# A change to a kernel

A Trainium2 kernel in raw Bass. Each change is traced through the code before it is run; then its result is given, and at the end why.

## The inputs

From the reference program:

~~~python
kernel_name = 'mk_macaron_d1_jaxref_r8_c68d62'
_drawn_inputs = setup_inputs
def setup_inputs(seed: int=0):
    np.random.seed(seed)
    _w = jnp.asarray
    def _L0_attn_setup():
        import jax, jax.numpy as jnp
        import numpy as np
        SHIFTS = (-32, -16, -4, -1, 1, 4, 16, 32)
        LN_EPS = 1e-05
        key = jax.random.key(seed)
        k_x, k_g, k_v, k_gm, k_bt = jax.random.split(key, 5)
        B, L, D = (4, 512, 128)
        n = len(SHIFTS) + 1
        scale = 1.0 / np.sqrt(D)
        x = jax.random.normal(k_x, (B, L, D), dtype=jnp.float32)
        gate_W = jax.random.normal(k_g, (n * D, D), dtype=jnp.float32) * scale
        value_W = jax.random.normal(k_v, (D, D), dtype=jnp.float32) * scale
        gamma = jnp.ones((D,), dtype=jnp.float32)
        beta = jnp.zeros((D,), dtype=jnp.float32)
        return {'x': x, 'gate_W': gate_W, 'value_W': value_W, 'gamma': gamma, 'beta': beta}
    _L0_attn_in = _L0_attn_setup()
    def _L0_ffn_setup():
        import jax, jax.numpy as jnp
        import numpy as np
        HIDDEN = 128
        NUM_EXPERTS = 8
        TOP_K = 2
        key = jax.random.key(seed)
        k_x, k_r, k_w1, k_w2 = jax.random.split(key, 4)
        x = jax.random.normal(k_x, (4, 256, HIDDEN), dtype=jnp.float32)
        router_w = jax.random.normal(k_r, (NUM_EXPERTS, HIDDEN), dtype=jnp.float32) * HIDDEN ** (-0.5)
        w1 = jax.random.normal(k_w1, (NUM_EXPERTS, HIDDEN, 2 * HIDDEN), dtype=jnp.float32) * HIDDEN ** (-0.5)
        w2 = jax.random.normal(k_w2, (NUM_EXPERTS, 2 * HIDDEN, HIDDEN), dtype=jnp.float32) * (2 * HIDDEN) ** (-0.5)
        return {'x': x, 'router_w': router_w, 'w1': w1, 'w2': w2}
    _L0_ffn_in = _L0_ffn_setup()
    _d = {'L0_attn_x': _L0_attn_in['x'], 'L0_attn_gate_W': _L0_attn_in['gate_W'], 'L0_attn_value_W': _L0_attn_in['value_W'], 'L0_attn_gamma': _L0_attn_in['gamma'], 'L0_attn_beta': _L0_attn_in['beta'], 'L0_ffn_router_w': _L0_ffn_in['router_w'], 'L0_ffn_w1': _L0_ffn_in['w1'], 'L0_ffn_w2': _L0_ffn_in['w2']}
    _x0 = _d['L0_attn_x']
    _d['L0_attn_x'] = jax.random.normal(jax.random.fold_in(jax.random.key(seed), 1), (4, 1024, 128), dtype=_x0.dtype)
    del _x0
    return _d
def setup_inputs(seed=0):
    import zlib
    import numpy as np
    out = dict(_drawn_inputs(seed))
    spreads = {'L0_attn_gamma': (1.0, 0.2), 'L0_attn_beta': (0.0, 0.1)}
    factors = {}
    for name, (base, spread) in spreads.items():
        noise = np.random.default_rng([zlib.crc32(name.encode()), seed]).standard_normal(out[name].shape)
        drawn = base * np.exp(spread * noise) if base else spread * noise
        out[name] = jnp.asarray(drawn.astype(out[name].dtype))
    for name, factor in factors.items():
        out[name] = (out[name] * factor).astype(out[name].dtype)
    return out
~~~

## The kernel

This version passes the check below. Parts that the changes do not touch are left out, as marked.

~~~python
from contextlib import ExitStack
import concourse.bass as bass
from concourse import mybir
F32 = mybir.dt.float32
I32 = mybir.dt.int32
U32 = mybir.dt.uint32
ALU = mybir.AluOpType
ACT = mybir.ActivationFunctionType
AX_X = mybir.AxisListType.X
P = 128
# ... lines 11 to 16 stand in the diff
    FH = FF // P
    NS = len(SHIFTS)
    U = NS + 1
    HALO = max(SHIFTS)
    TPS = SEQ // P
    HALF = SEQ // 2
    HT = TPS // 2
    TOPK = 2
    TILES = TOPK * TPS + E - 1
    PAIRS = (TILES + 1) // 2
    NSEG = 2 * BATCH
    NG = NSEG * PAIRS
    CHUNKS = 4
    CT = 2 * PAIRS // CHUNKS
    NU, NTB, NY, NTH = 3, 2, 4, 4
    GROUPS = 4
# ... lines 33 to 48 stand in the diff
        return 2 if pair % PAIRS < PAIRS - 1 or TILES % 2 == 0 else 1
    x_tiles = x_in.rearrange("b s d -> (b s) d").rearrange("(n p) d -> p n d", p=P)
    out_tiles = out.rearrange("b s d -> (b s) d").rearrange("(n p) d -> p n d", p=P)
    rows = TILES * P
    xs = [nc.dram_tensor(f"xs{k}", (rows, D), F32, kind="Internal").ap() for k in range(2)]
    ys = [nc.dram_tensor(f"ys{k}", (rows, D), F32, kind="Internal").ap() for k in range(2)]
    xs_tiles = [a.rearrange("(n p) d -> p n d", p=P) for a in xs]
    ys_tiles = [a.rearrange("(n p) d -> p n d", p=P) for a in ys]
    with ExitStack() as ctx:
        def sb(name, shape, dt=F32):
            return ctx.enter_context(nc.sbuf_tensor(name, shape, dt))
        def psum(name, shape):
            return ctx.enter_context(nc.psum_tensor(name, shape, F32))
        def sem(name):
            return ctx.enter_context(nc.semaphore(name))
# ... lines 64 to 66 left out
        mixT = sb("mixT", [P, U, P])
        rt_raw = sb("rt_raw", [E, D])
# ... lines 69 to 74 left out
        zeros = sb("zeros", [P, 4 * P])
# ... lines 76 to 79 left out
        xn = sb("xn", [P, 2, TPS, D])
        xnT = sb("xnT", [P, 2, HALF])
        xn2 = sb("xn2", [P, TPS, D])
        xm = sb("xm", [P, 2, HALF])
        xg = sb("xg", [P, 2, 2 * PAIRS, D])
# ... lines 85 to 87 left out
        y = sb("y", [P, NY, 2, D])
        g = sb("g", [P, TOPK, TPS, D])
        th = sb("th", [P, NTH, SEQ])
        prod = sb("prod", [P, 2, SEQ])
        acc = sb("acc", [P, SEQ])
        v_pad = sb("v_pad", [P, SEQ + 2 * HALO])
        o_mix = sb("o_mix", [P, TPS, D])
# ... lines 95 to 103 stand in the diff
        m_cnt = sb("m_cnt", [P, E, TPS])
        incl = sb("incl", [P, E, TPS])
        full = sb("full", [P, E, TPS])
        need = sb("need", [P, 3, E])
        place = sb("place", [P, E, TPS])
        where = sb("where", [P, TOPK, E, TPS])
        slot_f = sb("slot_f", [P, TOPK, TPS])
        slot = sb("slot", [P, RING, TOPK, TPS], U32)
# ... lines 112 to 118 stand in the diff
        ps_t = psum("ps_t", [P, NTB, 512])
        ps_r = psum("ps_r", [P, 512])
        logits = ps_r[:, 0:TPS * E].rearrange("p (j e) -> p j e", e=E)
        ranks = ps_r[:, 64:128].rearrange("p (e j) -> p e j", e=E)
# ... lines 123 to 129 stand in the diff
        s_hturn, s_hread = sem("h_turned"), sem("h_copied")
        s_down, s_yread = sem("down_done"), sem("y_copied")
        s_ystore = [sem(f"y_stored_{r}") for r in range(NY)]
        s_xg = [[sem(f"rows_in_{k}_{c}") for c in range(CHUNKS)] for k in range(2)]
        s_scat = [sem(f"rows_scattered_{k}") for k in range(2)]
        s_gath = [sem(f"rows_gathered_{k}") for k in range(GROUPS)]
        s_link = sem("dve_link")
        s_xn, s_lgt, s_gap, s_tanh = sem("xn_ready"), sem("logits_ready"), sem("gap_ready"), sem("tanh_ready")
# ... lines 138 to 216 stand in the diff
                sp.wait_ge(s_scat[n % 2], 16 * TOPK * TPS * (n // 2 + 1))
                if n >= 2:
                    sp.wait_ge(s_turned, turn_at["x", (n - 1) * PAIRS - 1] + 1)
                for c in range(CHUNKS):
                    w = slice(c * CT, min((c + 1) * CT, TILES))
                    sp.dma_start(xg[:, n % 2, w, :], xs_tiles[n % 2][:, w, :]).then_inc(s_xg[n % 2][c], 16)
            def store_y(G):
                n, q = divmod(G, PAIRS)
                if n >= 2 and q == 0:
                    for k in range(GROUPS):
                        sp.wait_ge(s_gath[k], 16 * TOPK * TG * (n - 1))
                sp.wait_ge(s_yread, G + 1)
                t = tiles_of(G)
                sp.dma_start(ys_tiles[n % 2][:, 2 * q:2 * q + t, :], y[:, G % NY, 0:t, :]).then_inc(s_ystore[G % NY], 16)
            def store_out(n):
                for k in range(GROUPS):
                    sp.wait_ge(s_comb, n * GROUPS + k + 1)
# ... lines 234 to 244 stand in the diff
            sp.wait_ge(s_out, 16 * GROUPS * BATCH)
        @block.tensor
        def _(pe):
            held = {}
            def turn_bank(key):
                n = turn_at[key]
# ... lines 251 to 253 left out
            def product_bank(key):
                n = product_at[key]
                if n >= NU:
                    pe.wait_ge(s_uread, n - NU + 1)
                return ps_u[:, n % NU, :]
            def turn_rows(G):
                n, q = divmod(G, PAIRS)
# ... lines 261 to 267 stand in the diff
                    i = pe.transpose(bank[:, t * P:(t + 1) * P], xg[:, n % 2, 2 * q + t, :], ident[:])
                i.then_inc(s_turned, 1)
            def up(G):
                pe.wait_ge(s_tevac, turn_at["x", G] + 1)
                if G == 0:
                    pe.wait_ge(s_w, 16 * (1 + FH))
                bank = product_bank(("up", G))
                for t in range(tiles_of(G)):
                    i = pe.matmul(bank[:, t * FF:(t + 1) * FF], xT[:, G % 2, t * P:(t + 1) * P],
                                  wts[:, bass.ds(held[G][t], 1), 0:FF], start=True, stop=True)
                i.then_inc(s_u, 1)
            def turn_h(G):
                pe.wait_ge(s_uread, product_at["up", G] + 1)
# ... lines 281 to 286 left out
            def down(G):
# ... lines 288 to 297 left out
            def turn_norm(n):
                for k in range(2):
                    pe.wait_ge(s_xn, 2 * n + k + 1)
                    bank = turn_bank(("route", n, k))
                    for j in range(HT):
                        i = pe.transpose(bank[:, j * P:(j + 1) * P], xn[:, n % 2, k * HT + j, :], ident[:])
                    i.then_inc(s_turned, 1)
            def router(n):
                if n:
                    pe.wait_ge(s_slot, n)
                for k in range(2):
                    pe.wait_ge(s_tevac, turn_at["route", n, k] + 1)
                    for j in range(HT):
                        i = pe.matmul(logits[:, k * HT + j, :], xnT[:, k, j * P:(j + 1) * P], rtT[:], start=True, stop=True)
                i.then_inc(s_lgt, 1)
            def rank(n):
                pe.wait_ge(s_cnt, n + 1)
                m = m_cnt[:].rearrange("p e j -> p (e j)")
                pe.matmul(ranks, later[:], m, start=True, stop=True)
                pe.matmul(totals, ones[:], m, start=True, stop=True).then_inc(s_rank, 1)
            def turn_mix_weights(r):
                if r == 0:
                    pe.wait_ge(s_mixw, 32)
                bank = turn_bank(("mixw", r))
                for k, u in enumerate(MIXW_ROUNDS[r]):
                    i = pe.transpose(bank[:, k * P:(k + 1) * P], mix_raw[:, u, :], ident[:])
                i.then_inc(s_turned, 1)
            def turn_norm2(s):
                for k in range(2):
                    pe.wait_ge(s_xn2, 2 * s + k + 1)
                    bank = turn_bank(("norm2", s, k))
                    for j in range(HT):
                        i = pe.transpose(bank[:, j * P:(j + 1) * P], xn2[:, k * HT + j, :], ident[:])
                    i.then_inc(s_turned, 1)
            def mix_unit(s, i):
                u, k = divmod(i, 2)
                pe.wait_ge(s_tevac, turn_at["norm2", s, k] + 1)
                bank = product_bank(("mix", s, i))
                pe.matmul(bank, mixT[:, u, :], xm[:, k, :], start=True, stop=True).then_inc(s_u, 1)
            def turn_mixed(s):
                pe.wait_ge(s_mixed, s + 1)
                for k in range(2):
                    bank = turn_bank(("mixed", s, k))
                    for j in range(HT):
                        c = (k * HT + j) * P
                        i = pe.transpose(bank[:, j * P:(j + 1) * P], acc[:, c:c + P], ident[:])
                    i.then_inc(s_turned, 1)
# ... lines 345 to 379 stand in the diff
                act.wait_ge(s_turned, turn_at[key] + 1)
                act.activation(dst, bank, ACT.Copy).then_inc(s_tevac, 1)
            def bank_of(key):
                return ps_t[:, turn_at[key] % NTB, :]
            def copy_rows(G):
                key, w = ("x", G), tiles_of(G) * P
                if G >= 2:
                    act.wait_ge(s_u, product_at["up", G - 2] + 1)
                copy_turned(key, xT[:, G % 2, 0:w], bank_of(key)[:, 0:w])
            def gelu(G):
                n, w = product_at["up", G], tiles_of(G)
                act.wait_ge(s_u, n + 1)
                if G >= 2:
                    act.wait_ge(s_hturn, G - 1)
                act.activation(h[:, G % 2, 0:w, :], ps_u[:, n % NU, 0:w * FF], ACT.Gelu).then_inc(s_uread, 1)
            def copy_y(G):
                w = tiles_of(G)
                act.wait_ge(s_down, G + 1)
                if G >= NY:
                    act.wait_ge(s_ystore[G % NY], 16 * (G // NY))
                act.activation(y[:, G % NY, 0:w, :], ps_d[:, 0:w * D], ACT.Copy).then_inc(s_yread, 1)
            def copy_norm(n):
                for k in range(2):
                    if n and k == 0:
                        act.wait_ge(s_lgt, n)
                    copy_turned(("route", n, k), xnT[:, k, :], bank_of(("route", n, k)))
            def gap_tanh(n):
                act.wait_ge(s_gap, n + 1)
                act.activation(top[:, 5, :], top[:, 4, :], ACT.Tanh, scale=0.5).then_inc(s_tanh, 1)
            def copy_norm2(s):
                for k in range(2):
                    if s and k == 0:
                        act.wait_ge(s_u, product_at["mix", s - 1, 2 * U - 1] + 1)
                    copy_turned(("norm2", s, k), xm[:, k, :], bank_of(("norm2", s, k)))
            def copy_mixed(s):
                for k in range(2):
                    if s and k == 0:
                        act.wait_ge(s_omix, s)
                    copy_turned(("mixed", s, k), o_mix[:, k * HT:(k + 1) * HT, :], bank_of(("mixed", s, k)))
            def unit(s, i):
# ... lines 420 to 433 left out
                used = NS * s + u - 1 - NTH
                if used >= 0 and k == 0:
                    act.wait_ge(s_gate, used + 1)
# ... lines 437 to 469 stand in the diff
            def link(t):
                nonlocal links
                links += 1
                t.then_inc(s_link, 1)
                dve.wait_ge(s_link, links)
            def copy_h(G):
                w = tiles_of(G)
                dve.wait_ge(s_hturn, G + 1)
                if G >= 2:
                    dve.wait_ge(s_down, G - 1)
                dve.tensor_copy(hT[:, G % 2, 0:w, :, :], ps_h[:, 0:w, :, :]).then_inc(s_hread, 1)
            def norm_stats(w, src, eps):
                for j in range(TPS):
                    t = dve.bn_stats(stats[:, w, j, :], src[:, j, :])
                link(t)
# ... lines 485 to 493 stand in the diff
                    if j % HT == HT - 1:
                        t.then_inc(ready, 1)
            def norm(n):
                b = seq_of(n)
                if n < BATCH:
                    dve.wait_ge(s_x[b], 16)
# ... lines 500 to 506 stand in the diff
                v1, r1, v2, r2, gap = (top[:, k, :] for k in range(5))
                k1, lg2, k2 = (pick[:, k, :, :] for k in range(3))
                s1, s2 = (chosen[:, k, :, :].rearrange("p e j -> p j e") for k in range(TOPK))
                by_e = order[:].unsqueeze(1).broadcast_to([P, TPS, E])
                dve.wait_ge(s_lgt, n + 1)
                link(dve.tensor_reduce(v1, logits, AX_X, ALU.max))
                link(dve.tensor_tensor(k1, logits, spread_e(v1), ALU.is_equal))
                link(dve.tensor_tensor(k1, k1, by_e, ALU.mult))
                link(dve.tensor_reduce(r1, k1, AX_X, ALU.max))
                link(dve.tensor_tensor(s1, k1, spread_e(r1), ALU.is_equal))
                link(dve.scalar_tensor_tensor(lg2, s1, BELOW_ALL, logits, ALU.mult, ALU.add))
# ... lines 518 to 525 left out
                dve.tensor_tensor(m_cnt[:], chosen[:, 0, :, :], chosen[:, 1, :, :], ALU.add).then_inc(s_cnt, 1)
            def places(n):
# ... lines 528 to 531 left out
                last = incl[:, :, TPS - 1:TPS].broadcast_to([P, E, TPS])
                link(dve.tensor_tensor(full[:], last, bounds[:].unsqueeze(1).broadcast_to([P, E, TPS]), ALU.is_gt))
                link(dve.tensor_reduce(tiles_, full[:], AX_X, ALU.add))
                link(dve.tensor_tensor_scan(ends, ones[:, 0:E], tiles_, 0.0, ALU.mult, ALU.add))
                link(dve.tensor_tensor(rows_, ends, tiles_, ALU.subtract))
                link(dve.scalar_tensor_tensor(place[:], rows_.unsqueeze(2).broadcast_to([P, E, TPS]), float(P), incl[:],
                                              ALU.mult, ALU.add))
                link(dve.tensor_tensor(place[:], place[:], ranks, ALU.add))
                link(dve.tensor_tensor(where[:], chosen[:], place[:].unsqueeze(1).broadcast_to([P, TOPK, E, TPS]), ALU.mult))
                link(dve.tensor_reduce(slot_f[:], where[:].rearrange("p k e j -> p k j e"), AX_X, ALU.add))
                dve.tensor_copy(slot[:, n % RING, :, :], slot_f[:]).then_inc(s_slot, 1)
# ... lines 543 to 551 stand in the diff
            def combine(n, k):
                dve.wait_ge(s_gath[k], 16 * TOPK * TG * (n + 1))
                for a in range(TOPK):
                    for j in range(k * TG, (k + 1) * TG):
                        xt = x_res[:, seq_of(n) * TPS + j, :]
                        t = dve.scalar_tensor_tensor(xt, g[:, a, j, :], wk[:, n % RING, a, j:j + 1], xt, ALU.mult, ALU.add)
                    if a == 0:
                        link(t)
                t.then_inc(s_comb, 1)
            def norm2(s):
                dve.wait_ge(s_comb, GROUPS * (s + 1))
# ... lines 563 to 569 stand in the diff
                    dve.wait_ge(s_turned, turn_at["mixed", s - 1, 1] + 1)
                vs = v_pad[:, HALO + SHIFTS[u - 1]:HALO + SHIFTS[u - 1] + SEQ]
                t = th[:, (NS * s + u - 1) % NTH, :]
                to = acc[:] if u == 1 else prod[:, u % 2, :]
                dve.scalar_tensor_tensor(to, t, 1.0, vs, ALU.add, ALU.mult).then_inc(s_gate, 1)
                if u > 1:
                    dve.wait_ge(s_gate, NS * s + u)
                    t = dve.tensor_tensor(acc[:], acc[:], prod[:, u % 2, :], ALU.add)
                    if u < NS:
                        link(t)
                    else:
                        t.then_inc(s_mixed, 1)
            def out_stats(s):
                dve.wait_ge(s_tevac, turn_at["mixed", s, 1] + 1)
                norm_stats(2, o_mix, 4 * LN_EPS)
            def out_add(s):
                for j in range(TPS):
                    t = dve.scalar_tensor_tensor(z_mix[:, j, :], o_mix[:, j, :], mv[:, 2, j, 0:1], gamma_b[:],
                                                 ALU.subtract, ALU.mult)
# ... lines 589 to 595 stand in the diff
                t.then_inc(s_omix, 1)
                dve.wait_ge(s_omix, s + 1)
            dve.memset(zeros[:], 0.0).then_inc(s_zeros, 1)
            for e in range(E):
                dve.memset(order[:, e:e + 1], float(E - e))
                dve.memset(bounds[:, e:e + 1], float(P * e))
            for i in range(2 * PAIRS):
                dve.memset(tile_no[:, i:i + 1], float(i))
            dve.memset(carry[:, :, 1:], 1.0)
# ... lines 605 to 636 stand in the diff
        def _(pool):
# ... lines 638 to 644 stand in the diff
                for j in range(TPS):
                    for k in range(TOPK):
                        pool.indirect_dma_start(
                            out=xs[n % 2], out_offset=bass.IndirectOffsetOnAxis(ap=slot[:, n % RING, k, j:j + 1], axis=0),
                            in_=xn[:, n % 2, j, :], in_offset=None).then_inc(s_scat[n % 2], 16)
            def gather(n):
                for r in range(NY):
                    pool.wait_ge(s_ystore[r], 16 * (n + 1) * (PAIRS // NY))
                for c in range(GROUPS):
                    if n:
                        pool.wait_ge(s_comb, (n - 1) * GROUPS + c + 1)
                    for j in range(c * TG, (c + 1) * TG):
                        for k in range(TOPK):
                            pool.indirect_dma_start(
# ... lines 659 to 665 stand in the diff
            pool.affine_select(out=later[:], in_=later[:], compare_op=ALU.is_ge, fill=0.0,
# ... lines 667 to 691 stand in the diff
    import concourse.bacc as _bacc
    from concourse import mybir as _mybir
    from concourse.bass_utils import run_bass_kernel_spmd as _run
    nc = _bacc.Bacc("TRN2", target_bir_lowering=False, num_devices=1)
    arrays, args = {}, []
    for name in _INS:
        a = _np.ascontiguousarray(inputs[name])
        arrays[f"in_{name}_dram"] = a
        args.append(nc.dram_tensor(f"in_{name}_dram", a.shape, _mybir.dt.from_np(a.dtype), kind="ExternalInput").ap())
    shape = arrays["in_L0_attn_x_dram"].shape
    args.append(nc.dram_tensor("out_0_dram", shape, _mybir.dt.float32, kind="ExternalOutput").ap())
# ... lines 703 to 705 left out
~~~

## The check

Each version is built for the chip and then run in the instruction-level simulator with its race detector on. The run must end, and the outputs must be finite and agree with the reference within bounds. A version can fail by a data race, a semaphore race, a deadlock, NaN or inf, wrong values, a read of memory that it has not written, or a refusal by the build. The simulator fills memory that was never written with NaN and refuses most reads of bytes that still belong to an earlier tile.

## Change 1, to the kernel above

~~~diff
--- before.py
+++ after.py
@@ -11,6 +11,7 @@
 SHIFTS = (0, -32, -16, -4, -1, 1, 4, 16, 32)
 LN_EPS = 1e-05
 BELOW_ALL = -3.0e38
+GUESS = float(0x5F3759DF)
 def macaron_program(nc, x_in, gate_W, value_W, gamma, beta, router_w, w1, w2, out):
     BATCH, SEQ, D = x_in.shape
     E, _, FF = w1.shape
@@ -33,16 +34,37 @@
     TG = TPS // GROUPS
     RING = 4
     assert D == P and FH == 2 and TPS == E == 8 and PAIRS % CHUNKS == 0 and PAIRS % NY == 0
-    TURN_STEP, NORM2_STEP, TURN2_STEP, OSTAT_STEP, OADD_STEP = 0, 0, 1, 1, 2
-    UNITS_AT = {2: 3, 3: 3, 4: 3, 5: 3, 6: 2, 7: 2, 8: 2, 9: 2}
-    GATES_AT = {4: (1,), 5: (2,), 6: (3,), 7: (4,), 8: (5,), 9: (6, 7), 10: (8,), 11: (9,)}
-    COMBINE_AT = {7: (0, 1), 8: (2, 3)}
+    COMBINE_AT = {4: (0,), 5: (1,), 7: (2,), 8: (3,)}
+    NORM2_STEP, TURN2_STEP = 8, 9
+    UNITS_FIRST = {9: 2, 10: 2, 11: 4}
+    UNITS_THEN = {0: 2, 1: 2, 2: 2, 3: 2, 4: 2, 5: 2}
+    GATES_FIRST = {11: (1,)}
+    GATES_THEN = {0: (2,), 1: (3,), 2: (4,), 3: (5,), 4: (6,), 5: (7,), 6: (8,), 7: (9,)}
+    TURN_STEP, OSTAT_STEP, OADD_STEP = 8, 8, 9
     MIXW_ROUNDS = (range(0, 4), range(4, 8), range(8, U))
     MIXW_AT = {4: 0, 5: 1, 6: 2}
-    def route_step(n):
-        return 3 if n >= 3 else 0
-    def units_before(q):
-        return sum(c for s, c in UNITS_AT.items() if s < q)
+    ROUTE_AT = [{}, {}, {}, {}]
+    for n in range(2, NSEG):
+        for k in range(4):
+            ROUTE_AT[k][(n - 2, k) if n < BATCH else ((n - 2, 10), (n - 2, 11), (n - 1, 0), (n - 1, 2))[k]] = n
+    MOVES = [("to", 0), ("to", 1), ("to", 2), ("from", 0), ("to", 3), ("from", 1)]
+    for n in range(BATCH, NSEG):
+        MOVES += [("from", n - 2), ("to", n)]
+    MOVES += [("from", NSEG - 2), ("from", NSEG - 1)]
+    def units_at(n, q):
+        if 0 <= n - 2 < BATCH and q in UNITS_THEN:
+            before = sum(UNITS_FIRST.values()) + sum(c for k, c in UNITS_THEN.items() if k < q)
+            return n - 2, range(before, before + UNITS_THEN[q])
+        if 0 <= n - 1 < BATCH and q in UNITS_FIRST:
+            before = sum(c for k, c in UNITS_FIRST.items() if k < q)
+            return n - 1, range(before, before + UNITS_FIRST[q])
+        return 0, range(0)
+    def gates_at(n, q):
+        if 0 <= n - 2 < BATCH and q in GATES_THEN:
+            return n - 2, GATES_THEN[q]
+        if 0 <= n - 1 < BATCH and q in GATES_FIRST:
+            return n - 1, GATES_FIRST[q]
+        return 0, ()
     def seq_of(n):
         return n % BATCH
     def tiles_of(pair):
@@ -95,9 +117,9 @@
         z_mix = sb("z_mix", [P, TPS, D])
         stats = sb("stats", [P, 3, TPS, 6])
         mv = sb("mv", [P, 3, TPS, 2])
-        veps = sb("veps", [P, 3, TPS])
+        veps = sb("veps", [P, TPS])
+        newton = sb("newton", [P, 2, TPS])
         rstd = sb("rstd", [P, 3, TPS])
-        m_half = sb("m_half", [P, TPS])
         top = sb("top", [P, 6, TPS])
         pick = sb("pick", [P, 3, TPS, E])
         chosen = sb("chosen", [P, TOPK, E, TPS])
@@ -112,7 +134,7 @@
         wk = sb("wk", [P, RING, TOPK, TPS])
         past = sb("past", [1, 2 * PAIRS, E])
         of_tile = sb("of_tile", [1, 2 * PAIRS])
-        expert = sb("expert", [1, 2, 2 * PAIRS], I32)
+        expert = sb("expert", [1, RING, 2 * PAIRS], I32)
         ps_u = psum("ps_u", [P, NU, 512])
         ps_h = psum("ps_h", [P, 2, FH, P])
         ps_d = psum("ps_d", [P, 512])
@@ -123,7 +145,7 @@
         totals = ps_r[:, 128:192]
         s_x = [sem(f"x_in_{b}") for b in range(BATCH)]
         s_w, s_rt, s_mixw, s_gb = (sem(f"{k}_in") for k in ("weights", "router", "mix_weights", "gamma_beta"))
-        s_zeros, s_xs0 = sem("zeros_ready"), sem("xs_cleared")
+        s_zeros, s_xs0 = sem("zeros_ready"), [sem(f"xs_cleared_{k}") for k in range(2)]
         s_clear, s_ident, s_const = sem("consts_cleared"), sem("ident_ready"), sem("dve_consts_ready")
         s_turned, s_tevac = sem("turned"), sem("turned_copied")
         s_u, s_uread = sem("product_ready"), sem("product_read")
@@ -138,79 +160,60 @@
         s_cnt, s_rank, s_slot, s_exp = sem("choice_ready"), sem("ranks_ready"), sem("slots_ready"), sem("experts_ready")
         s_comb, s_xn2 = sem("combined"), sem("xn2_ready")
         s_gate, s_mixed, s_omix = sem("gate_used"), sem("mixed_ready"), sem("mix_added")
-        s_var, s_rstd = [sem(f"var_ready_{w}") for w in range(3)], [sem(f"rstd_ready_{w}") for w in range(3)]
         s_out = sem("out_stored")
         def x_seq(b):
             return x_res[:, b * TPS:(b + 1) * TPS, :]
         def turn_uses():
-            at, n = {}, 0
-            def use(key):
-                nonlocal n
-                at[key] = n
-                n += 1
-            use(("router", 0))
-            for k in range(2):
-                use(("route", 0, k))
-            for G in range(-2, NG + 2):
-                if 0 <= G + 2 < NG:
-                    use(("x", G + 2))
-                if G < 0:
-                    continue
-                n_, q = divmod(G, PAIRS)
-                for key in side_turns(n_, q):
-                    use(key)
-            return at
-        def side_turns(n, q):
-            if n == 0 and q in MIXW_AT:
-                yield ("mixw", MIXW_AT[q])
-            if q == TURN_STEP and 0 <= n - 3 < BATCH:
-                yield ("mixed", n - 3, 0)
-                yield ("mixed", n - 3, 1)
-            if q == TURN2_STEP and 0 <= n - 2 < BATCH:
-                yield ("norm2", n - 2, 0)
-                yield ("norm2", n - 2, 1)
-            if n + 1 < NSEG and q == route_step(n) + 1:
-                yield ("route", n + 1, 0)
-                yield ("route", n + 1, 1)
+            keys = [("router", 0)] + [("route", n, k) for n in range(2) for k in range(2)]
+            for n in range(NSEG):
+                keys += [("x", n * PAIRS), ("x", n * PAIRS + 1)]
+                for q in range(PAIRS):
+                    if q + 2 < PAIRS:
+                        keys.append(("x", n * PAIRS + q + 2))
+                    if n == 0 and q in MIXW_AT:
+                        keys.append(("mixw", MIXW_AT[q]))
+                    if q == TURN_STEP and 0 <= n - 2 < BATCH:
+                        keys += [("mixed", n - 2, 0), ("mixed", n - 2, 1)]
+                    if q == TURN2_STEP and 0 <= n - 1 < BATCH:
+                        keys += [("norm2", n - 1, 0), ("norm2", n - 1, 1)]
+                    if (n, q) in ROUTE_AT[1]:
+                        keys += [("route", ROUTE_AT[1][n, q], k) for k in range(2)]
+            return {key: i for i, key in enumerate(keys)}
         def product_uses():
-            at, n = {}, 0
-            for G in range(-2, NG + 2):
-                if 0 <= G + 1 < NG:
-                    at["up", G + 1] = n
-                    n += 1
-                if G < 0:
-                    continue
-                n_, q = divmod(G, PAIRS)
-                for i in side_units(n_, q):
-                    at["mix", n_ - 2, i] = n
-                    n += 1
-            return at
-        def side_units(n, q):
-            if 0 <= n - 2 < BATCH:
-                return range(units_before(q), units_before(q) + UNITS_AT.get(q, 0))
-            return range(0)
+            keys = []
+            for n in range(NSEG):
+                keys.append(("up", n * PAIRS))
+                for q in range(PAIRS):
+                    if q + 1 < PAIRS:
+                        keys.append(("up", n * PAIRS + q + 1))
+                    s, units = units_at(n, q)
+                    keys += [("mix", s, i) for i in units]
+            return {key: i for i, key in enumerate(keys)}
         turn_at, product_at = turn_uses(), product_uses()
-        assert units_before(PAIRS) == 2 * U
+        assert sum(k[0] == "mix" for k in product_at) == 2 * U * BATCH
         block = ctx.enter_context(nc.Block())
         @block.sync
         def _(sp):
-            sp.dma_start(x_seq(0), x_tiles[:, 0:TPS, :]).then_inc(s_x[0], 16)
-            sp.dma_start(rt_raw[:], router_w).then_inc(s_rt, 16)
-            sp.wait_ge(s_zeros, 1)
-            for k in range(2):
+            def clear(k):
                 for c in range(0, TILES, 4):
                     w = min(4, TILES - c)
                     sp.dma_start(xs_tiles[k][:, c:c + w, :],
-                                 zeros[:, 0:w * D].rearrange("p (n d) -> p n d", d=D)).then_inc(s_xs0, 16)
+                                 zeros[:, 0:w * D].rearrange("p (n d) -> p n d", d=D)).then_inc(s_xs0[k], 16)
+            for b in range(2):
+                sp.dma_start(x_seq(b), x_tiles[:, b * TPS:(b + 1) * TPS, :]).then_inc(s_x[b], 16)
+                if b == 0:
+                    sp.dma_start(rt_raw[:], router_w).then_inc(s_rt, 16)
+            sp.wait_ge(s_zeros, 1)
+            clear(0)
             sp.dma_start(wts[:, :, 0:FF], w1.rearrange("e d f -> d e f")).then_inc(s_w, 16)
             for k in range(FH):
                 sp.dma_start(wts[:, :, FF + k * D:FF + (k + 1) * D],
                              w2.rearrange("e (k p) d -> p k e d", p=P)[:, k, :, :]).then_inc(s_w, 16)
-            sp.dma_start(x_seq(1), x_tiles[:, TPS:2 * TPS, :]).then_inc(s_x[1], 16)
+            clear(1)
+            for b in range(2, BATCH):
+                sp.dma_start(x_seq(b), x_tiles[:, b * TPS:(b + 1) * TPS, :]).then_inc(s_x[b], 16)
             sp.dma_start(mix_raw[:, 0:1, :], value_W.rearrange("(u e) d -> e u d", e=P)).then_inc(s_mixw, 16)
             sp.dma_start(mix_raw[:, 1:U, :], gate_W.rearrange("(u e) d -> e u d", e=P)).then_inc(s_mixw, 16)
-            for b in range(2, BATCH):
-                sp.dma_start(x_seq(b), x_tiles[:, b * TPS:(b + 1) * TPS, :]).then_inc(s_x[b], 16)
             sp.dma_start(gamma_b[:], gamma.rearrange("(a d) -> a d", a=1).partition_broadcast(P)).then_inc(s_gb, 16)
             sp.dma_start(beta_b[:], beta.rearrange("(a d) -> a d", a=1).partition_broadcast(P)).then_inc(s_gb, 16)
             def load_rows(n):
@@ -234,11 +237,12 @@
                     w = slice(seq_of(n) * TPS + k * TG, seq_of(n) * TPS + (k + 1) * TG)
                     sp.dma_start(out_tiles[:, w, :], x_res[:, w, :]).then_inc(s_out, 16)
             load_rows(0)
+            load_rows(1)
             for n in range(NSEG):
                 for q in range(PAIRS):
-                    if q == 8 and n + 1 < NSEG:
-                        load_rows(n + 1)
                     store_y(n * PAIRS + q)
+                if n + 1 < NSEG and n > 0:
+                    load_rows(n + 1)
                 if n - 1 >= BATCH:
                     store_out(n - 1)
             store_out(NSEG - 1)
@@ -261,7 +265,7 @@
                 pe.wait_ge(s_xg[n % 2][2 * q // CT], 16 * (n // 2 + 1))
                 if q == 0:
                     pe.wait_ge(s_exp, n + 1)
-                held[G] = [pe.value_load(expert[0:1, n % 2, 2 * q + t:2 * q + t + 1], min_val=0, max_val=E - 1)
+                held[G] = [pe.value_load(expert[0:1, n % RING, 2 * q + t:2 * q + t + 1], min_val=0, max_val=E - 1)
                            for t in range(tiles_of(G))]
                 bank = turn_bank(("x", G))
                 for t in range(tiles_of(G)):
@@ -345,35 +349,39 @@
             pe.wait_ge(s_ident, 1)
             pe.wait_ge(s_rt, 16)
             pe.transpose(turn_bank(("router", 0))[:, 0:E], rt_raw[:], ident[0:E, 0:E]).then_inc(s_turned, 1)
-            turn_norm(0)
-            router(0)
-            rank(0)
-            for G in range(-2, NG + 2):
-                if 0 <= G + 1 < NG:
-                    up(G + 1)
-                if 0 <= G < NG:
+            for n in range(2):
+                turn_norm(n)
+                router(n)
+                rank(n)
+            for n in range(NSEG):
+                first = n * PAIRS
+                turn_rows(first)
+                turn_rows(first + 1)
+                up(first)
+                for q in range(PAIRS):
+                    G = first + q
+                    if q + 1 < PAIRS:
+                        up(G + 1)
                     turn_h(G)
-                if 0 <= G - 1 < NG:
-                    down(G - 1)
-                if 0 <= G + 2 < NG:
-                    turn_rows(G + 2)
-                if G < 0:
-                    continue
-                n, q = divmod(G, PAIRS)
-                s = n - 2
-                if n == 0 and q in MIXW_AT:
-                    turn_mix_weights(MIXW_AT[q])
-                if q == TURN_STEP and 0 <= n - 3 < BATCH:
-                    turn_mixed(n - 3)
-                if q == TURN2_STEP and 0 <= s < BATCH:
-                    turn_norm2(s)
-                if n + 1 < NSEG and q == route_step(n) + 1:
-                    turn_norm(n + 1)
-                    router(n + 1)
-                for i in side_units(n, q):
-                    mix_unit(s, i)
-                if n + 1 < NSEG and q == route_step(n) + 3:
-                    rank(n + 1)
+                    if q:
+                        down(G - 1)
+                    if q + 2 < PAIRS:
+                        turn_rows(G + 2)
+                    if n == 0 and q in MIXW_AT:
+                        turn_mix_weights(MIXW_AT[q])
+                    if q == TURN_STEP and 0 <= n - 2 < BATCH:
+                        turn_mixed(n - 2)
+                    if q == TURN2_STEP and 0 <= n - 1 < BATCH:
+                        turn_norm2(n - 1)
+                    if (n, q) in ROUTE_AT[1]:
+                        turn_norm(ROUTE_AT[1][n, q])
+                        router(ROUTE_AT[1][n, q])
+                    s, units = units_at(n, q)
+                    for i in units:
+                        mix_unit(s, i)
+                    if (n, q) in ROUTE_AT[3]:
+                        rank(ROUTE_AT[3][n, q])
+                down(first + PAIRS - 1)
         @block.scalar
         def _(act):
             def copy_turned(key, dst, bank):
@@ -437,33 +445,38 @@
                 act.activation(th[:, (NS * s + u - 1) % NTH, k * HALF:(k + 1) * HALF], bank, ACT.Tanh,
                                scale=0.5).then_inc(s_uread, 1)
             copy_turned(("router", 0), rtT[:], bank_of(("router", 0))[:, 0:E])
-            copy_norm(0)
-            gap_tanh(0)
-            for G in range(-2, NG + 2):
-                if 0 <= G + 1 < NG:
-                    gelu(G + 1)
-                if 0 <= G - 1 < NG:
-                    copy_y(G - 1)
-                if 0 <= G + 2 < NG:
-                    copy_rows(G + 2)
-                if G < 0:
-                    continue
-                n, q = divmod(G, PAIRS)
-                s = n - 2
-                if n == 0 and q in MIXW_AT:
-                    us = MIXW_ROUNDS[MIXW_AT[q]]
-                    key = ("mixw", MIXW_AT[q])
-                    copy_turned(key, mixT[:, us[0]:us[-1] + 1, :], bank_of(key)[:, 0:len(us) * P])
-                if q == TURN_STEP and 0 <= n - 3 < BATCH:
-                    copy_mixed(n - 3)
-                if q == TURN2_STEP and 0 <= s < BATCH:
-                    copy_norm2(s)
-                if n + 1 < NSEG and q == route_step(n) + 1:
-                    copy_norm(n + 1)
-                for i in side_units(n, q):
-                    unit(s, i)
-                if n + 1 < NSEG and q == route_step(n) + 3:
-                    gap_tanh(n + 1)
+            for n in range(2):
+                copy_norm(n)
+                gap_tanh(n)
+            for n in range(NSEG):
+                first = n * PAIRS
+                copy_rows(first)
+                copy_rows(first + 1)
+                gelu(first)
+                for q in range(PAIRS):
+                    G = first + q
+                    if q + 1 < PAIRS:
+                        gelu(G + 1)
+                    if q:
+                        copy_y(G - 1)
+                    if q + 2 < PAIRS:
+                        copy_rows(G + 2)
+                    if n == 0 and q in MIXW_AT:
+                        us = MIXW_ROUNDS[MIXW_AT[q]]
+                        key = ("mixw", MIXW_AT[q])
+                        copy_turned(key, mixT[:, us[0]:us[-1] + 1, :], bank_of(key)[:, 0:len(us) * P])
+                    if q == TURN_STEP and 0 <= n - 2 < BATCH:
+                        copy_mixed(n - 2)
+                    if q == TURN2_STEP and 0 <= n - 1 < BATCH:
+                        copy_norm2(n - 1)
+                    if (n, q) in ROUTE_AT[1]:
+                        copy_norm(ROUTE_AT[1][n, q])
+                    s, units = units_at(n, q)
+                    for i in units:
+                        unit(s, i)
+                    if (n, q) in ROUTE_AT[3]:
+                        gap_tanh(ROUTE_AT[3][n, q])
+                copy_y(first + PAIRS - 1)
         @block.vector
         def _(dve):
             links = 0
@@ -485,9 +498,17 @@
                 for j in range(TPS):
                     t = dve.bn_aggr(mv[:, w, j, :], stats[:, w, j, :])
                 link(t)
-                dve.tensor_scalar(veps[:, w, :], mv[:, w, :, 1], eps, None, ALU.add).then_inc(s_var[w], 1)
-            def norm_apply(w, turn, src, dst, ready):
-                dve.wait_ge(s_rstd[w], turn + 1)
+                inv_std(w, eps)
+            def inv_std(w, eps):
+                r, sq = rstd[:, w, :], newton[:, 0, :]
+                dve.tensor_scalar(newton[:, 1, :], mv[:, w, :, 1], -0.5, -0.5 * eps, ALU.mult, ALU.add)
+                link(dve.tensor_scalar(veps[:], mv[:, w, :, 1], eps, None, ALU.add))
+                link(dve.tensor_scalar(r.bitcast(I32), veps[:].bitcast(I32), -0.5, GUESS, ALU.mult, ALU.add))
+                for _ in range(4):
+                    link(dve.tensor_tensor(sq, r, r, ALU.mult))
+                    link(dve.tensor_tensor(sq, sq, newton[:, 1, :], ALU.mult))
+                    link(dve.scalar_tensor_tensor(r, sq, 1.5, r, ALU.add, ALU.mult))
+            def norm_apply(w, src, dst, ready):
                 for j in range(TPS):
                     t = dve.tensor_scalar(dst[:, j, :], src[:, j, :], mv[:, w, j, 0:1], rstd[:, w, j:j + 1],
                                           ALU.subtract, ALU.mult)
@@ -500,7 +521,7 @@
                 norm_stats(0, x_seq(b), LN_EPS)
                 if n >= 2:
                     dve.wait_ge(s_scat[n % 2], 16 * TOPK * TPS * (n // 2))
-                norm_apply(0, n, x_seq(b), xn[:, n % 2, :, :], s_xn)
+                norm_apply(0, x_seq(b), xn[:, n % 2, :, :], s_xn)
             def spread_e(ap):
                 return ap.unsqueeze(2).broadcast_to([P, TPS, E])
             def choose(n):
@@ -543,9 +564,9 @@
                 link(dve.tensor_tensor(past[:], need[0:1, 2, :].unsqueeze(1).broadcast_to([1, 2 * PAIRS, E]),
                                        tile_no[:].unsqueeze(2).broadcast_to([1, 2 * PAIRS, E]), ALU.is_le))
                 link(dve.tensor_reduce(of_tile[:], past[:], AX_X, ALU.add))
-                if n >= 2:
-                    dve.wait_ge(s_turned, turn_at["x", (n - 1) * PAIRS - 1] + 1)
-                dve.tensor_scalar(expert[:, n % 2, :], of_tile[:], float(E - 1), None, ALU.min).then_inc(s_exp, 1)
+                if n >= RING:
+                    dve.wait_ge(s_turned, turn_at["x", (n - RING + 1) * PAIRS - 1] + 1)
+                dve.tensor_scalar(expert[:, n % RING, :], of_tile[:], float(E - 1), None, ALU.min).then_inc(s_exp, 1)
                 dve.wait_ge(s_tanh, n + 1)
                 dve.tensor_scalar(wk[:, n % RING, 0, :], top[:, 5, :], 0.25, 0.25, ALU.mult, ALU.add)
                 link(dve.tensor_scalar(wk[:, n % RING, 1, :], top[:, 5, :], -0.25, 0.25, ALU.mult, ALU.add))
@@ -563,7 +584,7 @@
                 norm_stats(1, x_seq(s), LN_EPS)
                 if s:
                     dve.wait_ge(s_turned, turn_at["norm2", s - 1, 1] + 1)
-                norm_apply(1, s, x_seq(s), xn2[:], s_xn2)
+                norm_apply(1, x_seq(s), xn2[:], s_xn2)
             def gate(s, u):
                 dve.wait_ge(s_uread, product_at["mix", s, 2 * u + 1] + 1)
                 if u == 1 and s:
@@ -589,7 +610,6 @@
                 if s == 0:
                     dve.wait_ge(s_gb, 32)
                 link(dve.tensor_tensor(x_seq(s), x_seq(s), beta_b[:].unsqueeze(1).broadcast_to([P, TPS, D]), ALU.add))
-                dve.wait_ge(s_rstd[2], s + 1)
                 for j in range(TPS):
                     xt = x_res[:, s * TPS + j, :]
                     t = dve.scalar_tensor_tensor(xt, z_mix[:, j, :], rstd[:, 2, j:j + 1], xt, ALU.mult, ALU.add)
@@ -605,32 +625,31 @@
             dve.memset(carry[:, :, 0:1], 0.0)
             dve.memset(ones[:], 1.0).then_inc(s_const, 1)
             dve.wait_ge(s_const, 1)
-            norm(0)
-            choose(0)
-            places(0)
-            for G in range(NG + 1):
-                if G < NG:
-                    copy_h(G)
-                n, q = divmod(G, PAIRS)
-                s = n - 2
-                if q == NORM2_STEP and 0 <= s < BATCH:
-                    norm2(s)
-                if q == OSTAT_STEP and 0 <= n - 3 < BATCH:
-                    out_stats(n - 3)
-                if q == OADD_STEP and 0 <= n - 3 < BATCH:
-                    out_add(n - 3)
-                if n + 1 < NSEG and q == route_step(n):
-                    norm(n + 1)
-                if n + 1 < NSEG and q == route_step(n) + 2:
-                    choose(n + 1)
-                if n + 1 < NSEG and q == route_step(n) + 3:
-                    places(n + 1)
-                if 0 <= s < BATCH:
-                    for u in GATES_AT.get(q, ()):
+            for n in range(2):
+                norm(n)
+                choose(n)
+                places(n)
+            for n in range(NSEG):
+                for q in range(PAIRS):
+                    copy_h(n * PAIRS + q)
+                    if 0 < n and q in COMBINE_AT:
+                        for k in COMBINE_AT[q]:
+                            combine(n - 1, k)
+                    s, gates = gates_at(n, q)
+                    for u in gates:
                         gate(s, u)
-                if 0 < n < NSEG:
-                    for k in COMBINE_AT.get(q, ()):
-                        combine(n - 1, k)
+                    if q == NORM2_STEP and 0 <= n - 1 < BATCH:
+                        norm2(n - 1)
+                    if q == OSTAT_STEP and 0 <= n - 2 < BATCH:
+                        out_stats(n - 2)
+                    if q == OADD_STEP and 0 <= n - 2 < BATCH:
+                        out_add(n - 2)
+                    if (n, q) in ROUTE_AT[0]:
+                        norm(ROUTE_AT[0][n, q])
+                    if (n, q) in ROUTE_AT[2]:
+                        choose(ROUTE_AT[2][n, q])
+                    if (n, q) in ROUTE_AT[3]:
+                        places(ROUTE_AT[3][n, q])
             for k in range(GROUPS):
                 combine(NSEG - 1, k)
         @block.gpsimd
@@ -638,7 +657,7 @@
             def scatter(n):
                 pool.wait_ge(s_slot, n + 1)
                 if n < 2:
-                    pool.wait_ge(s_xs0, 16 * 2 * -(-TILES // 4))
+                    pool.wait_ge(s_xs0[n], 16 * -(-TILES // 4))
                 else:
                     for c in range(CHUNKS):
                         pool.wait_ge(s_xg[n % 2][c], 16 * (n // 2))
@@ -659,7 +678,6 @@
                                 out=g[:, k, j, :], out_offset=None, in_=ys[n % 2],
                                 in_offset=bass.IndirectOffsetOnAxis(ap=slot[:, n % RING, k, j:j + 1], axis=0),
                             ).then_inc(s_gath[c], 16)
-            pool.memset(m_half[:], -0.5)
             pool.memset(ident[:], 0.0)
             pool.memset(later[:], -1.0).then_inc(s_clear, 1)
             pool.wait_ge(s_clear, 1)
@@ -667,25 +685,11 @@
                                base=0, pattern=[[-1, P]], channel_multiplier=1)
             pool.affine_select(out=ident[:], in_=ident[:], compare_op=ALU.not_equal, fill=1.0,
                                base=0, pattern=[[-1, P]], channel_multiplier=1).then_inc(s_ident, 1)
-            def inv_std(w, turn):
-                pool.wait_ge(s_var[w], turn + 1)
-                pool.tensor_tensor(rstd[:, w, :], veps[:, w, :], m_half[:], ALU.pow).then_inc(s_rstd[w], 1)
-            inv_std(0, 0)
-            scatter(0)
-            for n in range(NSEG):
-                if 0 <= n - 2 < BATCH:
-                    inv_std(1, n - 2)
-                if 0 <= n - 3 < BATCH:
-                    inv_std(2, n - 3)
-                if n + 1 < NSEG and route_step(n) == 0:
-                    inv_std(0, n + 1)
-                if n:
-                    gather(n - 1)
-                if n + 1 < NSEG:
-                    if route_step(n):
-                        inv_std(0, n + 1)
-                    scatter(n + 1)
-            gather(NSEG - 1)
+            for way, n in MOVES:
+                if way == "to":
+                    scatter(n)
+                else:
+                    gather(n)
 _INS = ['L0_attn_x', 'L0_attn_gate_W', 'L0_attn_value_W', 'L0_attn_gamma', 'L0_attn_beta', 'L0_ffn_router_w', 'L0_ffn_w1', 'L0_ffn_w2']
 def kernel(**inputs):
     import numpy as _np
~~~

### Trace

Step 1. Hunks in order.
- Constants: `GUESS`; new step tables, `ROUTE_AT`, `MOVES`, `units_at`, `gates_at`.
- Buffers: `veps` [P,8]; new `newton` [P,2,8]; `m_half` gone; `expert` gets RING=4 slots.
- Semaphores: `s_xs0` becomes two; `s_var`, `s_rstd` go.
- `turn_uses`, `product_uses`: key order for the `ps_t` and `ps_u` banks.
- SP: load order, `clear(k)`, `load_rows` after each segment's stores.
- PE, ACT, DVE: two prologue routings, then segments that drain.
- DVE: `inv_std` replaces the Pool pow; `expert` wait; `out_add` loses a wait.
- Pool: scatter waits `s_xs0[n]`; `MOVES` order.

Step 2. Numbers. BATCH=4, TPS=8, TILES=16+7=23, PAIRS=12, NSEG=8, U=10, NS=9, CT=6. Units: 2+2+4=8 first, 6×2=12 then, 20=2U. `sum(k[0] == "mix" ...)` is 80=2·10·4, so the assert holds. Gates 1 to 9 appear once each. SBUF growth is about 200 bytes; no sum needed.

Step 3. Does `inv_std` compute the right value, legally? `r.bitcast(I32)` = bits(veps)·(−0.5)+1597463007. The Trainium skill's VectorE page says integers are converted to fp32, exact only below 2^24; bits near 1.07e9 round by up to 64 units, negligible for a seed. The result is near 1.06e9, within int32. `newton[:, 1]` = −0.5·(var+eps); each round makes r·(1.5−0.5·v·r²). A seed off by about 3.5% converges to fp32 rounding in four rounds. Both operands are SBUF, 128 partitions, element-aligned. `expert` already writes I32 from fp32, so conversion on output occurs in printed code.

Step 4. Are same-engine reads ordered there? The skill warns DRAIN does not make a read-after-write safe. `mv` is closed by `link(t)` before `inv_std`. The write of `newton[:, 1]` carries no increment, but the next instruction is linked, and VectorE is strict FIFO; its first reader comes three links later. The last `link(... r ...)` covers `rstd` before `norm_apply`. For `out_add`, `rstd[:, 2]` was linked at q=8, so the removed `s_rstd[2]` wait leaves no gap. `veps` and `newton` are now shared by w=0,1,2, but all users are on DVE, and links close their last reads and writes before the next `inv_std` writes them. Every remaining user of `s_var`, `s_rstd` and `m_half` is removed in the diff.

Step 5. Do bank numbers match issue order? PE issues router, route 0, route 1 (keys 0 to 4), x first, x first+1, then per q: x G+2, mixw, mixed, norm2, route. `turn_uses` lists the same order and ACT copies in it. Products: up(first), then up(G+1) and the units; ACT's gelu and unit follow the same list. `down` and `copy_y` of the last pair come after the q loop on both engines.

Step 6. Prologue. DVE norm(0), choose(0), places(0) waits on PE rank(0) and ACT gap_tanh(0), both issued before the n=1 parts. router(1) waits `s_slot` 1; copy_norm(1) waits `s_lgt` 1. PE does not need segment-0 rows before finishing rank(1). This part progresses.

Step 7. Routing. `ROUTE_AT`: n=2 at (0,0..3); n=3 at (1,0..3); n=4 at (2,10),(2,11),(3,0),(3,2); n=7 at (5,10),(5,11),(6,0),(6,2). Does norm(4) see a finished x_seq(0)? combine(0) ends at (1,8), norm2(0) runs at (1,8), gates end at (2,7), out_add(0) runs at (2,9) and waits `s_omix`. norm(4) is at (2,10). For n=7: out_add(3) at (5,9), norm(7) at (5,10). The xn reuse waits `s_scat[0]` ≥ 512 for n=4, meaning scatters 0 and 2.

Step 8. Is `ps_r` still safe, with logits and ranks in one bank? router(n) waits `s_slot` n, incremented after places(n−1) read ranks; rank(n) waits `s_cnt`, after choose(n) read the logits. Those waits hold wherever the steps move. The lines reading `totals` are left out, but `incl` and `need` feed the slot computation.

Step 9. Rings. places(4) at (3,2) overwrites slot[0], wk[0], expert[0]. gather(0) finished, as DVE waited `s_gath` in combine(0) at (1,4); scatter 0 is covered by norm(4). `expert` waits `turn_at["x", 11]`, the last x of segment 0, behind all its value_loads. For n=7 the wait is x at 4·12−1=47, the last pair of segment 3. expert[2] and [3] are first writes, before `s_exp`.

Step 10. Mixing pipeline. In segment 2, units for s=1 run at q=9 to 11 and s=0's remaining at q=0 to 5. th reuse: u=5 at (n,1) waits `s_gate` ≥ 9s+1, gate 1 at the previous q=11. u=9 at q=5 waits 9s+5, gate 5 at q=3. u=2,3 at q=11 wait on the previous sequence's gates, done by q=7. gate(s,1) waits mixed s−1 turned, which is at q=8 of the same segment, before q=11. turn_mixed at q=8 waits `s_mixed` from q=7. turn_norm2 at q=9 waits `s_xn2` from DVE q=8, after combine(n−1,3) of q=8. The v_pad wait inside `unit` is among lines left out; gate 9 at q=7 precedes unit 0 at q=9, so such a wait can be satisfied.

Step 11. Pool and SP deadlock. `MOVES`: to0,to1,to2,from0,to3,from1,from2,to4,from3,to5,from4,to6,from5,to7,from6,from7. to2 needs places(2) at (0,3), before from0 is needed at (1,4). to3 needs places(3) at (1,3), before from1 at (2,4). to4 needs (3,2), with from2 ahead of it for combine(2) at (3,4). from4 follows to5, places(5) at (4,2), and is needed at (5,4). to7 needs (6,2). SP issues load_rows(n+1) after store_y(12n+11); PE and ACT finish down and copy_y of that pair before waiting for the next rows, so nothing upstream waits on the load. store_y at segment n waits gather n−2: segment 3 needs from1, which precedes it. store_out(4) waits `s_comb` 20 by (5,8).

Step 12. Semaphore mixing. `s_xs0[k]` gets six DMAs and is awaited at 96, the whole total. scatter(2) increments `s_scat[0]` only after `s_xg[0][c]` ≥ 16, so after SP saw 256. load_rows(2) waits scatter 2 and `turn_at["x", 11]`, so PE's earlier `s_xg` waits are past. gather(n) group c waits combine(n−1,c), which already awaited `s_gath[c]`. `s_ystore[r]` increments are serialised by copy_y's wait. No partial count can be met by a stray DMA.

Step 13. Remaining buffers. `xs` clearing precedes scatter per buffer, and all 23 tiles are covered (5·4+3). xT, h, hT and y keep G-based waits, unaffected by segment drains. xm waits mix (s−1,19), issued at (n,5), before norm2 copies at q=9.

Step 14. Weighing. No fault was found. The riskiest new access is norm(4)'s read of x_seq(0) at (2,10), closed by out_add at (2,9) with `dve.wait_ge(s_omix, s + 1)`. Residual risk lies in int32 handling in `r.bitcast(I32)` and in the unprinted waits. The forecast is a pass.

Verdict before the run: it passes the check (chance of passing: 85 in 100).

### Result

The version passed the check.

## Why change 1 passed

A near version deadlocked:

~~~text
DeadlockException: Deadlock detected!
simulate(): machine quiescent with 16 timeline(s) still parked — deadlock:
  Core 0: PE waits for DVE, DVE waits for PE.
  Core 0: PE is stuck at I-874 (Matmult, kernel.py:289): h_copied (Sem119) is 4 and must be >= 5. DVE I-9328 (TensorCopy, kernel.py:493) would add 1, but comes 4 instructions after I-9321, where DVE is stuck; 91 more instructions would add to it.
  Core 0: DVE is stuck at I-9321 (TensorScalarPtr, kernel.py:569): turned (Sem114) is 15 and must be >= 22. PE I-929 (Matmult, kernel.py:272) would add 1, but comes 20 instructions after I-874, where PE is stuck; 116 more instructions would add to it.
[cut]
~~~

From that version to this one:

~~~diff
--- before.py
+++ after.py
@@ -135,5 +135,5 @@
         past = sb("past", [1, 2 * PAIRS, E])
         of_tile = sb("of_tile", [1, 2 * PAIRS])
-        expert = sb("expert", [1, 2, 2 * PAIRS], I32)
+        expert = sb("expert", [1, RING, 2 * PAIRS], I32)
         ps_u = psum("ps_u", [P, NU, 512])
         ps_h = psum("ps_h", [P, 2, FH, P])
@@ -266,5 +266,5 @@
                 if q == 0:
                     pe.wait_ge(s_exp, n + 1)
-                held[G] = [pe.value_load(expert[0:1, n % 2, 2 * q + t:2 * q + t + 1], min_val=0, max_val=E - 1)
+                held[G] = [pe.value_load(expert[0:1, n % RING, 2 * q + t:2 * q + t + 1], min_val=0, max_val=E - 1)
                            for t in range(tiles_of(G))]
                 bank = turn_bank(("x", G))
@@ -565,7 +565,7 @@
                                        tile_no[:].unsqueeze(2).broadcast_to([1, 2 * PAIRS, E]), ALU.is_le))
                 link(dve.tensor_reduce(of_tile[:], past[:], AX_X, ALU.add))
-                if n >= 2:
-                    dve.wait_ge(s_turned, turn_at["x", (n - 1) * PAIRS - 1] + 1)
-                dve.tensor_scalar(expert[:, n % 2, :], of_tile[:], float(E - 1), None, ALU.min).then_inc(s_exp, 1)
+                if n >= RING:
+                    dve.wait_ge(s_turned, turn_at["x", (n - RING + 1) * PAIRS - 1] + 1)
+                dve.tensor_scalar(expert[:, n % RING, :], of_tile[:], float(E - 1), None, ALU.min).then_inc(s_exp, 1)
                 dve.wait_ge(s_tanh, n + 1)
                 dve.tensor_scalar(wk[:, n % RING, 0, :], top[:, 5, :], 0.25, 0.25, ALU.mult, ALU.add)
~~~

Routing for segment 2 now runs inside segment 0: `ROUTE_AT` puts places(2) at (0,3), where PE still has to read segment 0's expert numbers. With two slots, expert 2 would overwrite slot 0.

The near version guarded that with `if n >= 2` and a wait on `turn_at["x", (n - 1) * PAIRS - 1] + 1`. For n=2 that is pair 11. Counting keys (x 11 has index 21) gives 22, the value in the message. Turn 15, the next one, is x 7 at q=5, after the turn_h(5) that is likely stuck. DVE I-9321, likely the `expert` write, stops before copy_h(4). PE then needs h_copied 5 and has 4, so it never issues the remaining turns. The blocked PE line is not printed, though its place fits turn_h(5).

The wait also stood in the kernel before change 1. There places(2) ran in segment 1, after all of segment 0's turns had been issued ahead of it, so it could be met.

Here `expert[:, n % RING, :]` has four slots and `if n >= RING` skips the wait for n=2 and 3. For n=4 it waits for x 11 at (3,2), and for n=7 for x 47 at (6,2), both long past. The rule, that an engine must not wait for work queued behind its own later output, comes from the code and the message.

The trace in hindsight. The forecast was right. Step 9 decided it: slots 2 and 3 are first writes for n=2 and 3, and n=4 waits for x 11.

One detail is false and two are loose. Step 9: "DVE waited `s_gath` in combine(0) at (1,4)" covers only group 0; the four groups are awaited at (1,4), (1,5), (1,7) and (1,8), still before (3,2). Step 11: "load_rows(n+1) after store_y(12n+11)" holds only from n=1, since load_rows(1) is issued before the loop and `n > 0` skips it there. Step 2: "about 200 bytes" is 160 (expert +192, newton +64, veps −64, m_half −32).

Steps 5, 11 and 13 rested on left-out lines of turn_bank, turn_h and down; step 8 on those reading `totals`; step 10 on those of unit. The pass settles, in the simulator, the integer view in step 3 and those unseen waits. On a chip: not run.

To carry over. When routing is moved several segments ahead of its use, recount every ring that it writes: the reuse wait must name work that its engine's consumer can reach without that engine's later output.
